# A change to a kernel

A Trainium2 kernel in Tile. Each change is traced through the code before it is run; then its result is given, and at the end why.

## The inputs

The reference program's inputs, by name, type and shape:

~~~text
L0_attn_x: float32 [4, 512, 256]
L0_attn_W_K: float32 [16, 128, 256]
L0_attn_W_Q: float32 [16, 128, 256]
L0_attn_W_V: float32 [16, 128, 256]
L0_attn_W_O: float32 [256, 2048]
L0_ffn_down_w: float32 [256, 128]
L0_ffn_down_b: float32 [128]
L0_ffn_up_w: float32 [128, 256]
L0_ffn_up_b: float32 [256]
L0_ffn_router_w: float32 [256, 8]
L0_ffn_router_b: float32 [8]
L0_ffn_shared_w1: float32 [128, 128]
L0_ffn_shared_b1: float32 [128]
L0_ffn_shared_w2: float32 [128, 128]
L0_ffn_shared_b2: float32 [128]
L0_ffn_core_w: float32 [256, 256]
L0_ffn_core_b: float32 [256]
L0_ffn_e0_w1: float32 [128, 128]
L0_ffn_e0_b1: float32 [128]
L0_ffn_e0_w2: float32 [128, 128]
L0_ffn_e0_b2: float32 [128]
L0_ffn_e1_w1: float32 [128, 256]
L0_ffn_e1_b1: float32 [256]
L0_ffn_e1_w2: float32 [256, 128]
L0_ffn_e1_b2: float32 [128]
L0_ffn_e2_w1: float32 [128, 384]
L0_ffn_e2_b1: float32 [384]
L0_ffn_e2_w2: float32 [384, 128]
L0_ffn_e2_b2: float32 [128]
L0_ffn_e3_w1: float32 [128, 512]
L0_ffn_e3_b1: float32 [512]
L0_ffn_e3_w2: float32 [512, 128]
L0_ffn_e3_b2: float32 [128]
L0_ffn_e4_w1: float32 [128, 128]
L0_ffn_e4_b1: float32 [128]
L0_ffn_e4_w2: float32 [128, 128]
L0_ffn_e4_b2: float32 [128]
L0_ffn_e5_w1: float32 [128, 256]
L0_ffn_e5_b1: float32 [256]
L0_ffn_e5_w2: float32 [256, 128]
L0_ffn_e5_b2: float32 [128]
L0_ffn_e6_w1: float32 [128, 384]
L0_ffn_e6_b1: float32 [384]
L0_ffn_e6_w2: float32 [384, 128]
L0_ffn_e6_b2: float32 [128]
L0_ffn_e7_w1: float32 [128, 512]
L0_ffn_e7_b1: float32 [512]
L0_ffn_e7_w2: float32 [512, 128]
L0_ffn_e7_b2: float32 [128]
L0_c: float32 [4, 256]
L0_wmod: float32 [256, 1536]
~~~

## The kernel

This version passes the check below. Parts that the changes do not touch are left out, as marked.

~~~python
from contextlib import ExitStack
import numpy as np
import concourse.bass as bass
import concourse.tile as tile
from concourse import mybir
from concourse.bass import ts
from concourse.masks import make_causal_mask, make_identity
from concourse._compat import with_exitstack
F32 = mybir.dt.float32
F32R = mybir.dt.float32r
AF = mybir.ActivationFunctionType
ALU = mybir.AluOpType
AX = mybir.AxisListType
PSUM = bass.MemoryType.PSUM
P = 128
B, S, D = 4, 512, 256
H, DH = 16, 128
NT = S // P
DC = D // P
HG = 4
NG = H // HG
L = 128
HID = (128, 256, 384, 512, 128, 256, 384, 512)
E = len(HID)
NCH = sum(HID) // P
COST_LAMBDA = 1e-07
LN_EPS = 1e-05
SCALE = 1.0 / DH**0.5
MASKED = -1e10
BIG = 3e38
ORDER = (3, 2, 0, 6, 4, 5, 1, 7)
WHOLE = (1, 3, 6, 8, 11, 13, 16, 18)
PARTED = tuple(i for i in range(NCH) if i not in WHOLE)
PLACE = tuple(sum(HID[:e]) // P + c for e in ORDER for c in range(HID[e] // P))
def runs(blocks):
    out = []
    for x in blocks:
        if out and x == sum(out[-1]):
            out[-1][1] += 1
        else:
            out.append([x, 1])
    return out
N1, N2 = 0, NCH
UNITS = {
    **{f"first{u}": ([N1 + x for x in PLACE[4 * u : 4 * u + 4]], True) for u in range(NCH // 4)},
    **{
        f"second{u}": ([N2 + PLACE[i] for i in PARTED[4 * u : 4 * u + 4]], True)
        for u in range(len(PARTED) // 4)
    },
    "whole": ([N2 + PLACE[i] for i in WHOLE], False),
    "shared": ([2 * NCH, 2 * NCH + 1], True),
    "up": ([2 * NCH + 2, 2 * NCH + 3], False),
    "core": (list(range(2 * NCH + 4, 2 * NCH + 8)), True),
    "down": ([2 * NCH + 8, 2 * NCH + 9], True),
}
C_B1, C_B2, C_DOWN = 0, NCH + 1, NCH + 1 + E + 1
C_END = C_DOWN + 1
R_ROUTER, R_COST, R_DESC = 2 * D, 2 * D + E, 2 * D + 2 * E
R_END = R_DESC + E
E_AT = (256, 0, 384, 768)
E_STEP = 384
E_END = 1280
R = 32
NB = P // R
PAIR_AT = (0, 4, 7, 9)
PAIRS = 10
X = PAIRS * R
X_LAST = PAIR_AT[NT - 1] * R
LAG = 3
FFN_LAG = 3
FFN_OUT = 6
FFN_CORE = (19, 20)
BEFORE3 = 4
EARLY = 2
LATE_UNITS = (
    ("first3", "wu", 0),
    ("core", "T", 2),
    ("second2", "wu", 4),
    ("first4", "wu", 4),
    ("shared", "aTh", 5),
    ("up", "vf", 6),
)
@with_exitstack
def adaln_attention_moe_kernel(
    ctx: ExitStack,
    tc: tile.TileContext,
    x: bass.AP,
    wqk: bass.AP,
    wv: bass.AP,
    wo: bass.AP,
    wf: bass.AP,
    router: bass.AP,
    cols: bass.AP,
    rows: bass.AP,
    c_t: bass.AP,
    wmod: bass.AP,
    out: bass.AP,
):
    nc = tc.nc
    const = ctx.enter_context(tc.tile_pool(name="const", bufs=1))
    work = ctx.enter_context(tc.tile_pool(name="work", bufs=2))
    small = ctx.enter_context(tc.tile_pool(name="small", bufs=2))
    psum = ctx.enter_context(tc.tile_pool(name="psum", bufs=2, space=PSUM))
    dram = ctx.enter_context(tc.tile_pool(name="dram", bufs=1, space=bass.MemoryType.DRAM))
    def mm3(o, w, m, start: bool, stop: bool):
        (wh, wl), (mh, ml) = w, m
        nc.tensor.matmul(o, lhsT=wl, rhs=mh, start=start, stop=False)
        nc.tensor.matmul(o, lhsT=wh, rhs=ml, start=False, stop=False)
        nc.tensor.matmul(o, lhsT=wh, rhs=mh, start=False, stop=stop)
    def f32(a: bass.AP) -> bass.AP:
        return a.bitcast(F32)
    def rest(eng, lo, full, hi):
        return eng.tensor_tensor(lo, full, f32(hi), ALU.subtract)
    ctx.enter_context(tc.manual_schedule(engines={mybir.EngineType.PE}))
    xs = []
    for b in range(B):
        xs.append(const.tile([P, NT, D], F32, tag=f"x{b}", name=f"x{b}"))
    def load_x(b: int, pieces: int = 1):
        n = NT // pieces
        for i in range(pieces):
            r0 = b * S + i * n * P
            nc.sync.dma_start(
                xs[b][:, i * n : (i + 1) * n, :],
                x[r0 : r0 + n * P, :].rearrange("(t p) d -> p t d", p=P),
            )
    load_x(0, 2)
    cT = const.tile([P, DC, B], F32, tag="cT", name="cT")
    nc.sync.dma_start(cT, c_t.rearrange("(c p) b -> p c b", p=P))
    wm = {}
    def load_wm(n: int):
        for c in range(DC):
            tag = ("zh", "zl")[c]
            wm[n, c] = work.tile([P, 512], F32, tag=tag, name=f"wmod_{n}_{c}", bufs=3)
            nc.sync.dma_start(wm[n, c], wmod[ts(c, P), ts(n, 512)])
    def load_runs(to: bass.AP, src: list):
        at = 0
        for a in src:
            nc.sync.dma_start(to[:, at : at + a.shape[-1]], a)
            at += a.shape[-1]
    def load_unit(src, nm: str, early: bool = False, tag: str = "wu"):
        st = work.tile([P, 512], F32, tag="stage", name=f"st_{nm}")
        src = src if isinstance(src, list) else [src]
        n = sum(a.shape[-1] for a in src)
        st = st[:, :n]
        load_runs(st, src)
        if tag == "wu":
            u = const.tile([P, 2, 512], F32R, tag=tag, name=nm, bufs=10)
        else:
            u = work.tile([P, 2, 512], F32R, tag=tag, name=nm)
        hi, lo = u[:, 0, :n], u[:, 1, :n]
        if early:
            nc.scalar.copy(hi, st)
        else:
            nc.gpsimd.tensor_scalar(hi, st, 1.0, 1.0, ALU.mult, ALU.mult)
        rest(nc.gpsimd, lo, st, hi)
        return hi, lo
    def part(u, at: int, n: int):
        return u[0][:, at : at + n], u[1][:, at : at + n]
    later: dict[int, list] = {}
    wqk_u: dict[int, tuple] = {}
    wv_u: dict[int, tuple] = {}
    wo_u: dict[int, tuple] = {}
    wf_u: dict[str, tuple] = {}
    gb1 = const.tile([P, NCH], F32, tag="gb1", name="gb1")
    gb1p = const.tile([P, NCH, 2], F32R, tag="gb1p", name="gb1p")
    def load_wf(u: str, tag: str = "wu"):
        blocks, in_parts = UNITS[u]
        src = [wf[:, at * P : (at + n) * P] for at, n in runs(blocks)]
        if in_parts:
            wf_u[u] = load_unit(src, f"wf_{u}", tag=tag)
            return
        pool, bufs = (const, 10) if tag == "wu" else (work, 3)
        t = pool.tile([P, len(blocks) * P], F32, tag=tag, name=f"wf_{u}", bufs=bufs)
        load_runs(t, src)
        wf_u[u] = t
    sc_e = small.tile([P, DC, B], F32, bufs=1, tag="silu_e", name="sc_e")
    exp_c = nc.scalar.activation(sc_e, cT, AF.Exp, scale=-1.0)
    nc.vector.tensor_scalar(sc_e, sc_e, 1.0, None, ALU.add)
    nc.vector.reciprocal(sc_e, sc_e)
    sc = small.tile([P, DC, B], F32, bufs=1, tag="silu", name="sc")
    nc.vector.tensor_mul(sc, cT, sc_e)
    ct = const.tile([P, C_END], F32, tag="cols", name="cols")
    nc.gpsimd.dma_start(ct, cols)
    b1 = ct[:, C_B1:C_B2]
    with tc.issue_after(exp_c.ins):
        nc.scalar.activation(gb1, b1[:, :NCH], AF.Gelu)
        nc.scalar.copy(gb1p[:, :, 0], gb1)
    rest(nc.gpsimd, gb1p[:, :, 1], gb1, gb1p[:, :, 0])
    load_wm(0)
    wqk_u[0] = load_unit(wqk[0], "wqk0", True)
    wv_u[0] = load_unit(wv[0], "wv0", True)
    load_wm(1)
    load_wm(2)
    wqk_u[1] = load_unit(wqk[1], "wqk1", True)
    for b in range(1, B):
        load_x(b)
    rt = const.tile([P, R_END - R_ROUTER], F32, tag="rows", name="rows")
    nc.sync.dma_start(rt, rows[R_ROUTER:].partition_broadcast(P))
    router_w = const.tile([P, DC, 2 * E], F32, tag="router", name="router")
    nc.vector.memset(router_w, 0.0)
    nc.sync.dma_start(router_w[:, :, :E], router.rearrange("p (c n) -> p c n", n=E))
    minus_half = const.tile([P, NT], F32, tag="minus_half", name="minus_half")
    nc.gpsimd.memset(minus_half, -0.5)
    ident = const.tile([P, P], F32, tag="ident", name="ident")
    make_identity(nc, ident)
    mask = const.tile([P, NT, P], F32, tag="mask", name="mask")
    nc.vector.memset(mask[:, : NT - 1, :], 0.0)
    make_causal_mask(nc, mask[:, NT - 1, :], mask_val=MASKED)
    maskf = mask.rearrange("p t k -> p (t k)")
    def mod_w(c: int, f: int, n: int) -> bass.AP:
        return wm[f // 512, c][:, f % 512 : f % 512 + n]
    modT = const.tile([P, 8, B], F32, tag="modT", name="modT")
    def modulation(which: int):
        pt = psum.tile([P, 4, B], F32, tag="pj", name=f"pt_mod_{which}", bufs=3)
# ... lines 215 to 226 left out
    gates_d = dram.tile([B, 2, D], F32, tag="gates", name="gates_d")
    def make_gates():
        pm = psum.tile([B, 2, D], F32, tag="pj", name="pm", bufs=3)
# ... lines 230 to 238 left out
        g = work.tile([B, 2, D], F32, tag="kh", name="g_raw")
        nc.scalar.copy(g, pm)
        sgn = work.tile([B, 2, D], F32, tag="kl", name="g_sgn")
        nc.vector.tensor_scalar(sgn, g, 0.0, 2.0, ALU.is_ge, ALU.mult)
        mag = work.tile([B, 2, D], F32, tag="tmp", name="g_mag")
        nc.vector.tensor_scalar(mag, g, -1.0, None, ALU.mult)
        nc.vector.scalar_tensor_tensor(mag, mag, 0.25, g, op0=ALU.max, op1=ALU.max)
        gates = work.tile([B, 2, D], F32, tag="tmp", name="gates")
        nc.vector.scalar_tensor_tensor(gates, sgn, 1.0, mag, op0=ALU.subtract, op1=ALU.mult)
        nc.sync.dma_start(gates_d, gates)
    def gate_rows(b: int, which: int):
        t = const.tile([P, D], F32, tag=f"gate{b}", name=f"gate_{b}_{which}")
        nc.sync.dma_start(t, gates_d[b, which].partition_broadcast(P))
        return t
    def normed(b: int, which: int):
        st = small.tile([P, NT, 6], F32, tag="st", name=f"st_{b}_{which}")
        mv = small.tile([P, NT, 2], F32, tag="mv", name=f"mv_{b}_{which}")
# ... lines 256 to 259 left out
        rstd = small.tile([P, NT], F32, tag="rstd", name=f"rstd_{b}_{which}")
        nc.gpsimd.tensor_scalar(rstd, mv[:, :, 1], LN_EPS, 1.0, ALU.add, ALU.mult)
        nc.gpsimd.tensor_tensor(rstd, rstd, minus_half, ALU.pow)
        xn = work.tile([P, DC, NT, P], F32, tag="xn", name=f"xn_{b}_{which}", bufs=1)
# ... lines 264 to 277 left out
    def modulated(b: int, which: int):
        xn = xns[b, which]
        hi = const.tile([P, DC, S], F32R, tag=f"hTh{b}", name=f"hTh_{b}_{which}")
        lo = const.tile([P, DC, S], F32R, tag=f"hTl{b}", name=f"hTl_{b}_{which}")
        (h2T if which else hT)[b] = hi, lo
        first = not (b or which)
        whole = []
        for c in range(DC):
            ptr = psum.tile([P, S], F32, tag="pj", name=f"ptn_{b}_{which}_{c}", bufs=3)
# ... lines 287 to 301 left out
    def norm_batch(b: int, which: int):
        if which and b > 1:
            with tc.issue_after(recent["hidden"]):
                xns[b, which] = normed(b, which)
            return
        xns[b, which] = normed(b, which)
    def gate_attention(b: int):
        gate_a[b] = gate_rows(b, 0)
    def values(b: int, pr: int, u: int):
        hh, hl = hT[b]
        if u == 0:
            vs[b, pr] = (
                work.tile([P, NT - 1, 2 * DH], F32R, tag="vh", name=f"vh_{b}_{pr}", bufs=3),
                work.tile([P, NT - 1, 2 * DH], F32R, tag="vl", name=f"vl_{b}_{pr}", bufs=3),
                work.tile([P, 2 * DH], F32, tag="vf", name=f"vf_{b}_{pr}", bufs=3),
            )
        vh, vl, vf = vs[b, pr]
        pv = psum.tile([P, 2, 2 * DH], F32, tag="pj", name=f"pv_{b}_{pr}_{u}", bufs=3)
        for t in range(2):
            tok = ts(2 * u + t, P)
            for c in range(DC):
                mm3(
                    pv[:, t, :],
                    (hh[:, c, tok], hl[:, c, tok]),
                    part(wv_u[pr], c * 2 * DH, 2 * DH),
                    c == 0,
                    c == DC - 1,
                )
        n = 2 if u == 0 else 1
        s = slice(2 * u, 2 * u + n)
        nc.scalar.copy(vh[:, s, :], pv[:, :n, :])
        rest(nc.vector, vl[:, s, :], pv[:, :n, :], vh[:, s, :])
        if u:
            nc.scalar.copy(vf, pv[:, 1, :])
    def project(b: int, h: int, w: int):
        hh, hl = hT[b]
        nm = "qk"[w]
        pp = psum.tile([P, S], F32, tag="pj", name=f"p{nm}_{b}_{h}", bufs=3)
        for c in range(DC):
            mm3(
                pp,
                part(wqk_u[h], (DC * w + c) * DH, DH),
                (hh[:, c, :], hl[:, c, :]),
                c == 0,
                c == DC - 1,
            )
        f = 0 if w else P
        first = work.tile([P, P], F32, tag=f"{nm}f", name=f"{nm}f_{b}_{h}")
        hi = work.tile([P, S - f], F32R, tag=f"{nm}h", name=f"{nm}h_{b}_{h}")
        lo = work.tile([P, S - f], F32R, tag=f"{nm}l", name=f"{nm}l_{b}_{h}")
        nc.scalar.copy(first, pp[:, :P])
        nc.scalar.copy(hi, pp[:, f:])
        rest(nc.vector, lo, pp[:, f:], hi)
        return first, hi, lo
    def weights(b: int, h: int, q, k):
        e = work.tile([P, E_END], F32, tag="e", name=f"e_{b}_{h}")
        nm = small.tile([P, NT], F32, tag="nmax", name=f"nmax_{b}_{h}", bufs=4)
        tot = small.tile([P, NT], F32, tag="tot", name=f"tot_{b}_{h}", bufs=4)
        inv = small.tile([P, NT], F32, tag="inv", name=f"inv_{b}_{h}", bufs=4)
        for t in range(NT):
            n = (t + 1) * P
            ps = psum.tile([P, S], F32, tag="sc", name=f"ps_{b}_{h}_{t}")
# ... lines 364 to 386 left out
    def turned(b: int, h: int, e):
        tb = work.tile([P, NB, X], F32, tag="T", name=f"T_{b}_{h}")
        blocks = e.rearrange("p (n i s) -> p n i s", i=NB, s=R)
        to = tb.rearrange("p i (n r) -> p n i r", r=R)
# ... lines 391 to 399 left out
        moved = dram.tile([NB, R, NB, X], F32, tag="moved", name=f"moved_{b}_{h}")
# ... lines 401 to 404 left out
        aT = work.tile([P, NB, X], F32, tag="aT", name=f"aT_{b}_{h}", bufs=3)
        nc.sync.dma_start(aT, moved.rearrange("i s a x -> (i s) a x"))
        return aT
    def parted(b: int, h: int, aT):
        hi = work.tile([P, NB, X_LAST], F32R, tag="aTh", name=f"aTh_{b}_{h}")
        full = aT[:, :, :X_LAST]
        nc.scalar.copy(hi, full)
        lo = full.bitcast(F32R)
        rest(nc.gpsimd, lo, full, hi)
        return hi, lo, aT[:, :, X_LAST:]
    def mixed(b: int, h: int, aT):
        hi, lo, last = aT
        vh, vl, vf = vs[b, h // 2]
        d = ts(h % 2, DH)
        pz = psum.tile([P, NB, NT, R], F32, tag="av", name=f"pz_{b}_{h}", bufs=1)
# ... lines 420 to 423 left out
        zh = work.tile([P, S], F32R, tag="zh", name=f"zh_{b}_{h}", bufs=3)
        zl = work.tile([P, S], F32R, tag="zl", name=f"zl_{b}_{h}", bufs=3)
# ... lines 426 to 433 left out
        return zh, zl
    def pair(a: bass.AP) -> bass.AP:
        return a.unsqueeze(1).to_broadcast([P, 2, a.shape[-1]])
    outs: dict[tuple[int, int], list] = {}
    def project_out(b: int, h: int, z):
        g, j = h // HG, h % HG
        if j == 0:
            outs[b, g] = [
                psum.tile([P, 2, D], F32, tag=f"po{u}", name=f"po_{b}_{g}_{u}", bufs=1)
                for u in range(NT // 2)
            ]
        for u, po in enumerate(outs[b, g]):
# ... lines 446 to 454 left out
            if j == HG - 1:
                tmp = work.tile([P, 2, D], F32, tag="tmp", name=f"tmp_{b}_{g}_{u}")
# ... lines 457 to 461 left out
    def route(b: int):
        n = S // R
        def each(a: bass.AP) -> bass.AP:
            return a.unsqueeze(2).to_broadcast([R, n, E])
        def row(a: bass.AP) -> bass.AP:
            return a.unsqueeze(1).to_broadcast([R, n, E])
        def t2(nm):
            return small.tile([P, n], F32, tag=f"r_{nm}", name=f"r_{nm}_{b}", bufs=1)[:R]
        pl = psum.tile([P, S], F32, tag="pj", name=f"pl_{b}", bufs=3)[:R]
        parts = [(c, a) for c in range(DC) for a in h2T[b]]
        for i, (c, a) in enumerate(parts):
            nc.tensor.matmul(
                pl, lhsT=rw[:, c], rhs=a[:, c, :], start=i == 0, stop=i == len(parts) - 1
            )
        lt = work.tile([P, S], F32, tag="stage", name=f"lt_{b}")[:R]
        nc.vector.transpose(lt, pl)
        lt3 = lt.rearrange("p (j e) -> p j e", e=R)
        lg = small.tile([P, n * E], F32, tag="r_lg", name=f"r_lg_{b}", bufs=1)[:R]
        lg = lg.rearrange("p (j e) -> p j e", e=E)
        nc.vector.tensor_tensor(lg, lt3[:, :, :E], lt3[:, :, E : 2 * E], ALU.add)
        ex, s, hot1, gt = (
            lt[:, i * n * E : (i + 1) * n * E].rearrange("p (j e) -> p j e", e=E) for i in range(4)
        )
        nc.vector.tensor_tensor(lg, lg, row(rbias[:R]), ALU.add)
        m, sm, f, g1, g2 = (t2(nm) for nm in ("m", "sm", "f", "g1", "g2"))
        desc = rt[:R, R_DESC - R_ROUTER : R_DESC - R_ROUTER + E]
        def top(hot):
            nc.vector.tensor_reduce(m, lg, AX.X, ALU.max)
            nc.vector.tensor_tensor(lg, lg, each(m), ALU.subtract)
            nc.vector.scalar_tensor_tensor(s, lg, 0.0, row(desc), op0=ALU.is_ge, op1=ALU.mult)
            nc.vector.tensor_reduce(f, s, AX.X, ALU.max)
            nc.vector.tensor_tensor(hot, s, each(f), ALU.is_equal)
        def exp(to, a, spare):
            if b < 2:
                nc.scalar.activation(to, a, AF.Exp)
                return
            nc.scalar.activation(to, a, AF.Tanh, scale=0.5)
            nc.vector.tensor_scalar(spare, to, -1.0, 1.0, ALU.mult, ALU.add)
            nc.vector.reciprocal(spare, spare)
            nc.vector.scalar_tensor_tensor(to, to, 1.0, spare, op0=ALU.add, op1=ALU.mult)
        top(hot1)
        exp(ex, lg, gt)
        nc.vector.tensor_reduce(sm, ex, AX.X, ALU.add)
        nc.vector.reciprocal(sm, sm)
        nc.vector.scalar_tensor_tensor(lg, hot1, -BIG, lg, op0=ALU.mult, op1=ALU.add)
        top(gt)
        exp(g1, m, g2)
        nc.vector.scalar_tensor_tensor(g1, g1, 1.0, sm, op0=ALU.subtract, op1=ALU.mult)
        last_exps["route"] = nc.scalar.activation(g1, g1, AF.Tanh, scale=-0.5).ins
        nc.vector.tensor_scalar(g2, g1, -0.5, 0.5, ALU.mult, ALU.add)
        nc.vector.tensor_scalar(g1, g1, 0.5, 0.5, ALU.mult, ALU.add)
        nc.vector.tensor_tensor(hot1, hot1, each(g1), ALU.mult)
        nc.vector.tensor_tensor(gt, gt, each(g2), ALU.mult)
        ge = s.rearrange("p j e -> p (j e)")
        nc.vector.tensor_tensor(
            ge.rearrange("p (e j) -> p j e", e=E), hot1, gt, ALU.add
        )
        turned_gt = ex.rearrange("p j e -> p (j e)")
        nc.vector.transpose(turned_gt, ge)
        gates_e = dram.tile([E, S], F32, tag=f"gates_e{b}", name=f"gates_e_{b}")
        nc.sync.dma_start(
            gates_e.rearrange("(k a) (j r) -> (a j) k r", a=R // n, r=R),
            turned_gt.rearrange("p (k r) -> p k r", r=R),
        )
        routed[b] = gates_e
    def w1(i: int):
        return part(wf_u[f"first{i // 4}"], (i % 4) * P, P) if i < NCH else part(
            wf_u["shared"], 0, P
        )
    def w2(i: int):
        if i == NCH:
            return part(wf_u["shared"], P, P)
        if i in WHOLE:
            return wf_u["whole"][:, ts(WHOLE.index(i), P)]
        k = PARTED.index(i)
        return part(wf_u[f"second{k // 4}"], (k % 4) * P, P)
    idle = const.tile([P, E], F32, tag="idle", name="idle")
    cvec = const.tile([P, 1], F32, tag="cvec", name="cvec")
    def idle_output(e: int, mine: list[int]):
        pc = psum.tile([P, 2], F32, tag="pj", name=f"pc_{e}", bufs=3)
        products = []
        for i in mine:
            w = w2(i)
            if i in WHOLE:
                products.append((pc[:, :1], w, gb1[:, PLACE[i] : PLACE[i] + 1]))
            else:
                products += [(pc, a, gb1p[:, PLACE[i], :]) for a in reversed(w)]
        products.sort(key=lambda p: p[0].shape[-1], reverse=True)
        for n, (o, w, m) in enumerate(products):
            nc.tensor.matmul(o, lhsT=w, rhs=m, start=n == 0, stop=n == len(products) - 1)
        if products[0][0] is pc:
            nc.vector.tensor_reduce(idle[:, e : e + 1], pc, AX.X, ALU.add)
        else:
            nc.vector.tensor_copy(idle[:, e : e + 1], pc[:, :1])
    def constant():
        b2s = small.tile([P, 2], F32, tag="b2s", name="b2s", bufs=1)
        nc.vector.tensor_reduce(b2s[:, :1], ct[:, C_B2 : C_B2 + E], AX.X, ALU.add)
        nc.vector.scalar_tensor_tensor(
            b2s[:, :1], ct[:, C_B2 + E : C_B2 + E + 1], 0.1, b2s[:, :1], op0=ALU.mult, op1=ALU.add
        )
        nc.vector.tensor_reduce(b2s[:, 1:], idle, AX.X, ALU.add)
        nc.vector.tensor_tensor(cvec, b2s[:, :1], b2s[:, 1:], ALU.add)
    def output_bias():
        out_b = work.tile([P, 2, D], F32, tag="tmp", name="out_b")
        nc.sync.dma_start(
            out_b.rearrange("p k d -> p (k d)"), rows[:R_ROUTER].partition_broadcast(P)
        )
        obias = const.tile([P, D], F32, tag="mask", name="obias")
        nc.gpsimd.tensor_tensor(obias, out_b[:, 0, :], out_b[:, 1, :], ALU.add)
        return obias
    begun: dict[int, mybir.Instruction] = {}
    def before_chunks(b: int):
        hh, hl = h2T[b]
        pd = psum.tile([P, S], F32, tag="pj", name=f"pd_{b}", bufs=3)
        for c in range(DC):
            mm3(pd, part(wf_u["down"], c * L, L), (hh[:, c, :], hl[:, c, :]), c == 0, c == DC - 1)
        with ExitStack() as after:
            for i in last_exps.values() if b == 0 else ():
                after.enter_context(tc.issue_after(i))
            nc.scalar.activation(pd, pd, AF.Gelu, bias=ct[:, C_DOWN : C_DOWN + 1])
        ghh = work.tile([P, S], F32R, tag="vh", name=f"ghh_{b}", bufs=3)
        ghl = work.tile([P, S], F32R, tag="vl", name=f"ghl_{b}", bufs=3)
        nc.vector.tensor_copy(ghh, pd)
        begun[b] = rest(nc.vector, ghl, pd, ghh).ins
        return ghh, ghl
    prepared: dict[int, tuple] = {}
    HALVES = (slice(0, S // 2), slice(S // 2, S))
    class Mixture:
        def __init__(self, b: int):
            self.b = b
            self.hidden_in = prepared[b]
            self.oacc = work.tile([P, S], F32, tag="kh", name=f"oacc_{b}")
            self.gx = [
                work.tile([P, DC, S], F32R, tag="aT", name=f"gx{k}_{b}", bufs=3) for k in "hl"
            ]
            self.parted = 0
            self.accs = {}
            self.spreads = {}
            self.pys = []
            experts = (*ORDER, E)
            self.place = {e: b * (E + 1) + p for p, e in enumerate(experts)}
            self.order = [
                (e, c, n)
# ... lines 605 to 609 left out
        def first(self, k: int, at: int):
            b = self.b
            e, c, n = self.order[k]
            if e < E and c == 0:
                self.spreads[e] = work.tile(
                    [P, S], F32, tag="spread", name=f"spread_{b}_{e}", bufs=2
                )
                nc.sync.dma_start(self.spreads[e], routed[b][e].partition_broadcast(P))
            third = b and at % 3 == 2
            ph = psum.tile(
                [P, S], F32, tag="av" if third else "sc", name=f"ph_{b}_{k}", bufs=1 if third else 2
            )
            mm3(ph, w1(k), self.hidden_in, True, True)
            bias = b1[:, NCH:] if e == E else b1[:, PLACE[k] : PLACE[k] + 1]
            if k in WHOLE:
                tag = "aTh" if b and WHOLE.index(k) % 3 == 2 else "qh"
                hid = work.tile([P, S], F32, tag=tag, name=f"hid_{b}_{k}")
                recent["hidden"] = nc.scalar.activation(
                    hid, ph, AF.Gelu, bias=bias
                ).ins
                return k, hid
            hid = work.tile([P, S], F32, tag="e", name=f"hid_{b}_{k}")
            nc.scalar.activation(hid, ph, AF.Gelu, bias=bias)
            self.parted += 1
            tag = "v" if self.parted % 4 == 3 else "z"
            ah = work.tile([P, S], F32R, tag=f"{tag}h", name=f"ah_{b}_{k}", bufs=3)
            al = work.tile([P, S], F32R, tag=f"{tag}l", name=f"al_{b}_{k}", bufs=3)
            if e == E:
                nc.scalar.activation(ah, hid, AF.Copy, scale=0.1)
                nc.vector.scalar_tensor_tensor(
                    al, hid, 0.1, f32(ah), op0=ALU.mult, op1=ALU.subtract
                )
            else:
                recent["hidden"] = nc.scalar.copy(ah, hid).ins
                recent["parted"] = rest(nc.vector, al, hid, ah).ins
            return k, (ah, al)
        def second(self, k: int, act, s: slice = slice(0, S)):
            b = self.b
            e, c, n = self.order[k]
            if c == 0:
                mine = (b or self.place[e] > 3) and s.start == 0
                self.accs[e, s.start] = psum.tile(
                    [P, s.stop - s.start],
                    F32,
                    tag=f"po{self.place[e] % 2}" if mine else "pj",
                    name=f"acc_{b}_{e}_{s.start}",
                    bufs=1 if mine else 3,
                )
            acc = self.accs[e, s.start]
            if k in WHOLE:
                nc.tensor.matmul(acc, lhsT=w2(k), rhs=act[:, s], start=c == 0, stop=c == n - 1)
            else:
                mm3(acc, w2(k), [a[:, s] for a in act], c == 0, c == n - 1)
            if c == n - 1:
                if b == 0 and e < E:
                    idle_output(e, list(range(k - n + 1, k + 1)))
                self.expert(e, s)
        def expert(self, e: int, s: slice):
            b, acc, oacc = self.b, self.accs[e, s.start], self.oacc
            if e == E:
                if s.start == 0:
                    self.oF = work.tile([P, S], F32, tag="kl", name=f"oF_{b}")
                nc.vector.scalar_tensor_tensor(
                    self.oF[:, s], acc, cvec, oacc[:, s], op0=ALU.add, op1=ALU.add
                )
                return
            to = oacc
            if e != self.start:
                to = work.tile([P, S], F32, tag="kl", name=f"part_{b}_{e}")
            nc.vector.scalar_tensor_tensor(
                to, acc, idle[:, e : e + 1], self.spreads[e], op0=ALU.subtract, op1=ALU.mult
            )
            if e != self.start:
                recent["added"] = nc.gpsimd.tensor_tensor(oacc, oacc, to, ALU.add).ins
        def gelu_inputs(self):
            hh, hl = h2T[self.b]
            gxh, gxl = self.gx
            hF = work.tile([P, DC, S], F32, tag="T", name=f"h2F_{self.b}")
            for c in range(DC):
                nc.gpsimd.tensor_tensor(hF[:, c, :], f32(hh[:, c, :]), f32(hl[:, c, :]), ALU.add)
                nc.scalar.activation(hF[:, c, :], hF[:, c, :], AF.Gelu)
                nc.gpsimd.tensor_scalar(gxh[:, c, :], hF[:, c, :], 1.0, 1.0, ALU.mult, ALU.mult)
                rest(nc.gpsimd, gxl[:, c, :], hF[:, c, :], gxh[:, c, :])
        def gate_bias(self, obias):
            b = self.b
            self.gate = gate_rows(b, 1)
            gbias = work.tile([P, D], F32, tag="vf", name=f"gbias_{b}", bufs=3)
            nc.gpsimd.tensor_tensor(gbias, obias, self.gate, ALU.mult)
            for u in range(NT // 2):
                xu = xs[b][:, 2 * u : 2 * u + 2, :]
                nc.gpsimd.tensor_tensor(xu, xu, pair(gbias), ALU.add)
        def core(self, u: int):
            py = psum.tile([P, 2, D], F32, tag="pj", name=f"py_{self.b}_{u}", bufs=3)
            self.pys.append(py)
            gxh, gxl = self.gx
            for t in range(2):
                tok = ts(2 * u + t, P)
                for c in range(DC):
                    mm3(
                        py[:, t, :],
                        (gxh[:, c, tok], gxl[:, c, tok]),
                        part(wf_u["core"], c * D, D),
                        c == 0 and t == 0,
                        False,
                    )
        def outputs(self, us=range(NT // 2)):
            b = self.b
            for u in us:
                py = self.pys[u]
                y = work.tile([P, 2, D], F32, tag="tmp", name=f"y_{b}_{u}")
                xu = xs[b][:, 2 * u : 2 * u + 2, :]
                r0 = b * S + 2 * u * P
                for t in range(2):
                    tok = ts(2 * u + t, P)
                    nc.tensor.matmul(
                        py[:, t, :], lhsT=self.oF[:, tok], rhs=wf_u["up"], start=False, stop=t == 1
                    )
                if b < B - 1:
                    nc.vector.tensor_tensor(y, py, pair(self.gate), ALU.mult)
                    nc.gpsimd.tensor_tensor(y, y, xu, ALU.add)
                    nc.sync.dma_start(
                        out[r0 : r0 + 2 * P, :].rearrange("(t p) d -> p t d", p=P), y
                    )
                else:
                    for t in range(2):
                        nc.vector.tensor_tensor(y[:, t, :], py[:, t, :], self.gate, ALU.mult)
                        eng = nc.vector if u else nc.gpsimd
                        eng.tensor_tensor(y[:, t, :], y[:, t, :], xu[:, t, :], ALU.add)
                        nc.sync.dma_start(out[r0 + t * P : r0 + (t + 1) * P, :], y[:, t, :])
    def all_ffn():
        going = []
        at = 0
        before = None
        for b in range(B):
            m = Mixture(b)
            for k in range(NCH + 1):
                begun = m.first(k, at)
                if len(going) == FFN_LAG:
                    mm, done_k, act = going.pop(0)
                    halves = mm.b == B - 1 and mm.order[done_k][0] == mm.last
                    for s in HALVES if halves else (slice(0, S),):
                        mm.second(done_k, act, s)
                going.append((m, *begun))
                at += 1
                if k == FFN_OUT and before:
                    before.outputs()
                if k == 10:
                    with tc.issue_after(recent["added"]):
                        m.gelu_inputs()
                if at == NCH + FFN_LAG:
                    constant()
                if b == 0 and k == 12:
                    obias = output_bias()
                if k == (3 if b else 14):
                    with tc.issue_after(recent["added"]):
                        m.gate_bias(obias)
                if b + 1 < B:
                    if k == 16:
                        prepared[b + 1] = before_chunks(b + 1)
                    if k in FFN_CORE:
                        m.core(len(m.pys))
                yield
            before = m
        m.core(0)
        *others, (_, *args) = going
        for _, *a in others:
            m.second(*a)
        m.core(1)
        for s in HALVES:
            m.second(*args, s)
        m.outputs()
        yield
# ... lines 782 to 785 left out
        for _ in modulated(0, 0):
# ... lines 787 to 790 left out
    N = len(order)
    waiting = []
    done = []
    begun_norms = []
    def modulate(b: int, which: int):
        m = modulated(b, which)
        next(m)
        begun_norms.append(m)
    def end_norm():
        for m in begun_norms:
            next(m)
        begun_norms.clear()
    def finish(n: int, b: int, h: int, z):
        project_out(b, h, z)
        if h == H - 1:
            later.setdefault(n + 1, []).append((norm_batch, b, 1))
            later.setdefault(n + 3 + (b > 1) + (BEFORE3 - 1) * (b > 2), []).append((modulate, b, 1))
            later.setdefault(n + 4 + (b > 1) + (BEFORE3 - 1) * (b > 2), []).append((route, b))
    def part_one(k: int):
        b, h, aT = waiting[k]
        waiting[k] = b, h, parted(b, h, aT)
    b, h = order[0]
    q, k = project(b, h, 0), project(b, h, 1)
    values(b, h // 2, 0)
    ctx.enter_context(tc.issue_after(recent["norm"]))
    rw = const.tile([P, DC, R], F32R, tag="rw", name="rw")
# ... lines 817 to 820 left out
    rbias = const.tile([P, E], F32, tag="rbias", name="rbias")
# ... lines 822 to 826 left out
    for n, (b, h) in enumerate(order):
        scores = weights(b, h, q, k)
        nb, nh = order[n + 1] if n + 1 < N else (None, None)
        next(scores)
        _, least, *_ = next(scores)
        if n < HG * (B - 1):
            if h == 0:
                with tc.issue_after(least):
                    norm_batch(b + 1, 0)
            if h == 2:
                modulate(b + 1, 0)
        if b == 0 and h < HG:
            if h + 2 < HG:
                wqk_u[h + 2] = load_unit(wqk[h + 2], f"wqk{h + 2}")
            if h == 0:
                wv_u[1] = load_unit(wv[1], "wv1")
            if h in (1, 2):
                wo_u[h - 1] = load_unit(wo[h - 1], f"wo{h - 1}")
        for f, *args in later.pop(n, ()):
            f(*args)
        if nb is not None:
            q = project(nb, nh, 0)
        next(scores)
        if nb is not None:
            k = project(nb, nh, 1)
        end_norm()
        e, _, exp, by_sum = next(scores)
        if len(waiting) > 1:
            part_one(-2)
        if h % 2 == 0:
            values(b, h // 2, 1)
        elif nb is not None:
            values(nb, nh // 2, 0)
        else:
            last_exps["head"] = exp
            prepared[0] = before_chunks(0)
        if done:
            finish(n, *done.pop())
        if len(waiting) == LAG:
            db, dh, aT = waiting.pop(0)
            done.append((db, dh, mixed(db, dh, aT)))
        with ExitStack() as after:
            if nb is None:
                after.enter_context(tc.issue_after(begun[0]))
            waiting.append((b, h, turned(b, h, e)))
        with tc.issue_after(by_sum):
            if b == B - 1 and h + HG < H:
                wqk_u[h + HG] = load_unit(wqk[h + HG], f"wqk{h + HG}")
                if h % 2 == 0:
                    wv_u[(h + HG) // 2] = load_unit(wv[(h + HG) // 2], f"wv{(h + HG) // 2}")
            if b == 0 and h >= HG and h % 2 == 0:
                wo_u[h // 2] = load_unit(wo[h // 2], f"wo{h // 2}")
            if b == B - 1 and h + HG >= H:
                for u in (
                    ("down", "first0"),
                    ("whole", "second0"),
                    ("first1",),
                    ("first2", "second1"),
                )[h + HG - H]:
                    load_wf(u)
    steps = all_ffn()
    for _ in range(EARLY):
        next(steps)
    with tc.issue_after(recent["z"]):
        part_one(-2)
    n = N
    going = True
    while going:
        for f, *args in later.pop(n, ()):
# ... lines 896 to 899 left out
        if waiting:
            db, dh, aT = waiting.pop(0)
            done.append((db, dh, mixed(db, dh, aT)))
        if n == N:
            with tc.issue_after(recent["z"]):
                part_one(-1)
        for u, tag, at in LATE_UNITS:
            if at == n - N:
                with tc.issue_after(by_sum):
                    load_wf(u, tag)
        for _ in range(2 if n - N <= LAG else 3):
            going = next(steps, True) is None
        n += 1
def kernel(**inputs):
# ... lines 914 to 916 left out
    def chunked(w):
        return w.reshape(-1, P, w.shape[1]).transpose(1, 0, 2).reshape(P, -1)
    def heads(w):
        return w.reshape(H, DH, DC, P).transpose(0, 3, 2, 1)
# ... lines 921 to 925 left out
    w1 = np.concatenate(firsts, axis=1)
    w2 = np.concatenate([chunked(w) for w in seconds], axis=1)
    full = NCH * P
# ... lines 929 to 966 left out
    for name, v in packed.items():
        v = np.ascontiguousarray(v)
        arrays[f"in_{name}"] = v
        args.append(
            nc.dram_tensor(
# ... lines 972 to 974 left out
    args.append(nc.dram_tensor("out_0", (B * S, D), F32, kind="ExternalOutput").ap())
# ... lines 976 to 980 left out
~~~

## The check

Each version is built for the chip and then run in the instruction-level simulator with its race detector on. The run must end, and the outputs must be finite and agree with the reference within bounds. A version can fail by a data race, a semaphore race, a deadlock, NaN or inf, wrong values, a read of memory that it has not written, or a refusal by the build. The simulator fills memory that was never written with NaN and refuses most reads of bytes that still belong to an earlier tile. Tile gives a tile its slot at its first write; tiles of one tag take their slots in the order in which the code first writes them, while other ready work may be reordered; a deadlock over slots is found when the kernel is built. The race detector takes semaphore waits and drains, with what follows from them, as order. Queue order serves between TensorE's matmuls and transposes, except in the row-tile case below; on another engine it does not order a compute instruction's write after an earlier compute instruction's read, whatever the distance. It also counts as data races, when nothing orders them, two engines on one PSUM bank and 32-partition quadrant, reads included; two matmuls from different row tiles of one tiling mode into one bank and quadrant; and two Pool instructions in which different Q7 cores both read or both write the same 16 partitions, the cores being counted from each operand's start partition. A wait on an engine's compute instruction covers its earlier compute instructions. Most reads of SBUF or PSUM bytes last written under another tensor's name are refused, padding included.

## Change 1, to the kernel above

~~~diff
--- before.py
+++ after.py
@@ -66,18 +66,21 @@
 PAIRS = 10
 X = PAIRS * R
 X_LAST = PAIR_AT[NT - 1] * R
+LAST_USE = {f"second{u}": PARTED[4 * u + 3] for u in range(len(PARTED) // 4)}
 LAG = 3
 FFN_LAG = 3
 FFN_OUT = 6
 FFN_CORE = (19, 20)
 BEFORE3 = 4
 EARLY = 2
+TO_PART = tuple(u for u, (_, in_parts) in UNITS.items() if in_parts)
+PART_AT = (17, 19, *range(20, 28), 33)
 LATE_UNITS = (
     ("first3", "wu", 0),
-    ("core", "T", 2),
-    ("second2", "wu", 4),
+    ("second2", "aTh", 2),
     ("first4", "wu", 4),
-    ("shared", "aTh", 5),
+    ("core", "wu", 4),
+    ("shared", "T", 5),
     ("up", "vf", 6),
 )
 @with_exitstack
@@ -137,17 +140,11 @@
         for a in src:
             nc.sync.dma_start(to[:, at : at + a.shape[-1]], a)
             at += a.shape[-1]
-    def load_unit(src, nm: str, early: bool = False, tag: str = "wu"):
+    def load_unit(src, nm: str, early: bool = False):
         st = work.tile([P, 512], F32, tag="stage", name=f"st_{nm}")
-        src = src if isinstance(src, list) else [src]
-        n = sum(a.shape[-1] for a in src)
-        st = st[:, :n]
-        load_runs(st, src)
-        if tag == "wu":
-            u = const.tile([P, 2, 512], F32R, tag=tag, name=nm, bufs=10)
-        else:
-            u = work.tile([P, 2, 512], F32R, tag=tag, name=nm)
-        hi, lo = u[:, 0, :n], u[:, 1, :n]
+        nc.sync.dma_start(st, src)
+        u = const.tile([P, 2, 512], F32R, tag="wu", name=nm, bufs=10)
+        hi, lo = u[:, 0], u[:, 1]
         if early:
             nc.scalar.copy(hi, st)
         else:
@@ -162,17 +159,39 @@
     wo_u: dict[int, tuple] = {}
     wf_u: dict[str, tuple] = {}
     gb1 = const.tile([P, NCH], F32, tag="gb1", name="gb1")
-    gb1p = const.tile([P, NCH, 2], F32R, tag="gb1p", name="gb1p")
+    parts_d: dict[str, bass.AP] = {}
+    wf_t: dict[str, bass.AP] = {}
+    def wf_runs(u: str):
+        return [wf[:, at * P : (at + n) * P] for at, n in runs(UNITS[u][0])]
+    def part_wf(u: str):
+        n = len(UNITS[u][0]) * P
+        st = work.tile([P, 512], F32, tag="stage", name=f"st_wf_{u}")[:, :n]
+        load_runs(st, wf_runs(u))
+        d = parts_d[u] = dram.tile([P, 3, n], F32, tag=f"wfp_{u}", name=f"wfp_{u}")
+        if u.startswith("second"):
+            nc.sync.dma_start(d[:, 2, :], st)
+        hi = work.tile([P, 512], F32R, tag="stage", name=f"hi_wf_{u}")[:, :n]
+        nc.scalar.copy(hi, st)
+        nc.sync.dma_start(d[:, 0, :], f32(hi))
+        rest(nc.gpsimd, st.bitcast(F32R), st, hi)
+        nc.sync.dma_start(d[:, 1, :], st)
     def load_wf(u: str, tag: str = "wu"):
         blocks, in_parts = UNITS[u]
-        src = [wf[:, at * P : (at + n) * P] for at, n in runs(blocks)]
-        if in_parts:
-            wf_u[u] = load_unit(src, f"wf_{u}", tag=tag)
+        n = len(blocks) * P
+        pool, bufs = (const, 10) if tag == "wu" else (work, 3 if tag == "vf" else 2)
+        if not in_parts:
+            wf_u[u] = pool.tile([P, n], F32, tag=tag, name=f"wf_{u}", bufs=bufs)
+            load_runs(wf_u[u], wf_runs(u))
             return
-        pool, bufs = (const, 10) if tag == "wu" else (work, 3)
-        t = pool.tile([P, len(blocks) * P], F32, tag=tag, name=f"wf_{u}", bufs=bufs)
-        load_runs(t, src)
-        wf_u[u] = t
+        t = wf_t[u] = pool.tile([P, 2, 512], F32, tag=tag, name=f"wf_{u}", bufs=bufs)
+        wf_u[u] = t[:, 0, :n].bitcast(F32R), t[:, 1, :n].bitcast(F32R)
+        if u.startswith("second"):
+            nc.sync.dma_start(t[:, 1, :n], parts_d[u][:, 2, :])
+        else:
+            load_parts(u)
+    def load_parts(u: str):
+        n = len(UNITS[u][0]) * P
+        nc.sync.dma_start(wf_t[u][:, :, :n], parts_d[u][:, :2, :])
     sc_e = small.tile([P, DC, B], F32, bufs=1, tag="silu_e", name="sc_e")
     exp_c = nc.scalar.activation(sc_e, cT, AF.Exp, scale=-1.0)
     nc.vector.tensor_scalar(sc_e, sc_e, 1.0, None, ALU.add)
@@ -184,8 +203,6 @@
     b1 = ct[:, C_B1:C_B2]
     with tc.issue_after(exp_c.ins):
         nc.scalar.activation(gb1, b1[:, :NCH], AF.Gelu)
-        nc.scalar.copy(gb1p[:, :, 0], gb1)
-    rest(nc.gpsimd, gb1p[:, :, 1], gb1, gb1p[:, :, 0])
     load_wm(0)
     wqk_u[0] = load_unit(wqk[0], "wqk0", True)
     wv_u[0] = load_unit(wv[0], "wv0", True)
@@ -492,8 +509,8 @@
             nc.vector.tensor_reduce(f, s, AX.X, ALU.max)
             nc.vector.tensor_tensor(hot, s, each(f), ALU.is_equal)
         def exp(to, a, spare):
-            if b < 2:
-                nc.scalar.activation(to, a, AF.Exp)
+            if b == 0:
+                last_exps["route"] = nc.scalar.activation(to, a, AF.Exp).ins
                 return
             nc.scalar.activation(to, a, AF.Tanh, scale=0.5)
             nc.vector.tensor_scalar(spare, to, -1.0, 1.0, ALU.mult, ALU.add)
@@ -507,7 +524,7 @@
         top(gt)
         exp(g1, m, g2)
         nc.vector.scalar_tensor_tensor(g1, g1, 1.0, sm, op0=ALU.subtract, op1=ALU.mult)
-        last_exps["route"] = nc.scalar.activation(g1, g1, AF.Tanh, scale=-0.5).ins
+        nc.scalar.activation(g1, g1, AF.Tanh, scale=-0.5)
         nc.vector.tensor_scalar(g2, g1, -0.5, 0.5, ALU.mult, ALU.add)
         nc.vector.tensor_scalar(g1, g1, 0.5, 0.5, ALU.mult, ALU.add)
         nc.vector.tensor_tensor(hot1, hot1, each(g1), ALU.mult)
@@ -528,31 +545,25 @@
         return part(wf_u[f"first{i // 4}"], (i % 4) * P, P) if i < NCH else part(
             wf_u["shared"], 0, P
         )
-    def w2(i: int):
+    def w2(i: int, b: int):
         if i == NCH:
             return part(wf_u["shared"], P, P)
         if i in WHOLE:
             return wf_u["whole"][:, ts(WHOLE.index(i), P)]
         k = PARTED.index(i)
+        if b == 0:
+            return wf_t[f"second{k // 4}"][:, 1, ts(k % 4, P)]
         return part(wf_u[f"second{k // 4}"], (k % 4) * P, P)
     idle = const.tile([P, E], F32, tag="idle", name="idle")
     cvec = const.tile([P, 1], F32, tag="cvec", name="cvec")
     def idle_output(e: int, mine: list[int]):
-        pc = psum.tile([P, 2], F32, tag="pj", name=f"pc_{e}", bufs=3)
-        products = []
-        for i in mine:
-            w = w2(i)
-            if i in WHOLE:
-                products.append((pc[:, :1], w, gb1[:, PLACE[i] : PLACE[i] + 1]))
-            else:
-                products += [(pc, a, gb1p[:, PLACE[i], :]) for a in reversed(w)]
-        products.sort(key=lambda p: p[0].shape[-1], reverse=True)
-        for n, (o, w, m) in enumerate(products):
-            nc.tensor.matmul(o, lhsT=w, rhs=m, start=n == 0, stop=n == len(products) - 1)
-        if products[0][0] is pc:
-            nc.vector.tensor_reduce(idle[:, e : e + 1], pc, AX.X, ALU.add)
-        else:
-            nc.vector.tensor_copy(idle[:, e : e + 1], pc[:, :1])
+        pc = psum.tile([P, 1], F32, tag="pj", name=f"pc_{e}", bufs=3)
+        for n, i in enumerate(mine):
+            at = PLACE[i]
+            nc.tensor.matmul(
+                pc, lhsT=w2(i, 0), rhs=gb1[:, at : at + 1], start=n == 0, stop=n == len(mine) - 1
+            )
+        nc.vector.tensor_copy(idle[:, e : e + 1], pc)
     def constant():
         b2s = small.tile([P, 2], F32, tag="b2s", name="b2s", bufs=1)
         nc.vector.tensor_reduce(b2s[:, :1], ct[:, C_B2 : C_B2 + E], AX.X, ALU.add)
@@ -621,8 +632,10 @@
             )
             mm3(ph, w1(k), self.hidden_in, True, True)
             bias = b1[:, NCH:] if e == E else b1[:, PLACE[k] : PLACE[k] + 1]
-            if k in WHOLE:
+            if k in WHOLE or (not b and k < NCH):
                 tag = "aTh" if b and WHOLE.index(k) % 3 == 2 else "qh"
+                if not b:
+                    tag = ("qh", "e")[k % 2]
                 hid = work.tile([P, S], F32, tag=tag, name=f"hid_{b}_{k}")
                 recent["hidden"] = nc.scalar.activation(
                     hid, ph, AF.Gelu, bias=bias
@@ -656,13 +669,15 @@
                     bufs=1 if mine else 3,
                 )
             acc = self.accs[e, s.start]
-            if k in WHOLE:
-                nc.tensor.matmul(acc, lhsT=w2(k), rhs=act[:, s], start=c == 0, stop=c == n - 1)
+            if k in WHOLE or (not b and k < NCH):
+                nc.tensor.matmul(acc, lhsT=w2(k, b), rhs=act[:, s], start=c == 0, stop=c == n - 1)
             else:
-                mm3(acc, w2(k), [a[:, s] for a in act], c == 0, c == n - 1)
+                mm3(acc, w2(k, b), [a[:, s] for a in act], c == 0, c == n - 1)
             if c == n - 1:
                 if b == 0 and e < E:
                     idle_output(e, list(range(k - n + 1, k + 1)))
+                    for u in [u for u, at in LAST_USE.items() if k - n < at <= k]:
+                        load_parts(u)
                 self.expert(e, s)
         def expert(self, e: int, s: slice):
             b, acc, oacc = self.b, self.accs[e, s.start], self.oacc
@@ -844,6 +859,8 @@
                 wo_u[h - 1] = load_unit(wo[h - 1], f"wo{h - 1}")
         for f, *args in later.pop(n, ()):
             f(*args)
+        if n in PART_AT:
+            part_wf(TO_PART[PART_AT.index(n)])
         if nb is not None:
             q = project(nb, nh, 0)
         next(scores)
~~~

### Trace

1. The hunks, in order.
- Constants: `LAST_USE`, `TO_PART` and `PART_AT` are new. In `LATE_UNITS`, second2 moves to tag aTh at 2, core to wu at 4, shared to T at 5.
- `load_unit`: loses its list and tag forms; wu only.
- `gb1p` removed. `part_wf` writes hi, lo (and a raw copy for second units) to DRAM tiles `wfp_*` through tag stage. `load_wf` and `load_parts` read them back into F32 tiles `[P, 2, 512]`, viewed as F32R.
- The ACT copy and Pool subtract that built `gb1p` are removed.
- `route`: Exp only for b == 0; `last_exps["route"]` moves onto it.
- `w2(i, b)`: for b == 0 returns raw F32 columns. `idle_output` uses a `[P, 1]` PSUM tile.
- `first`/`second`: batch 0 experts use whole F32 `hid`, tags qh and e in turn; `load_parts` follows the last raw use.
- Main loop: `part_wf` at the n of `PART_AT`.

2. Constants. `NCH` = (1+2+3+4)·2 = 20, so there are five first units. `PARTED` = 0, 2, 4, 5, 7, 9, 10, 12, 14, 15, 17, 19, so there are three second units. With shared, core and down, `TO_PART` has 11 names. `PART_AT` has 2 + 8 + 1 = 11 entries, so `PART_AT.index(n)` is always in range. first0 is parted at n = 17, second0 at 23, core at 27, down at 33. The first read is `load_wf("down")` at b = 3, h = 12. The printed conditions (`n < HG * (B - 1)`, h == 0 starts the next batch) fit an order of groups, then batches, then four heads, which puts that read at n = 60. Every `parts_d` key exists by then.

3. `part_wf`, first trip, first0. `load_runs(st, ...)` fills 512 columns; `nc.scalar.copy(hi, st)` rounds into the second stage tile; `d[:, 0, :]` takes `f32(hi)`; `rest(nc.gpsimd, st.bitcast(F32R), st, hi)` writes the remainder over st elementwise; `d[:, 1, :]` takes st. Can the raw copy of a second unit see the remainder? `d[:, 2, :]` is a read of st traced before the in-place write, so Tile makes the Pool write wait for that DMA. The DMA page of the Trainium skill says queues give no such order and only the completion semaphore does; Tile emits that wait. Both DMA ends are F32, so no cast occurs on the sync queue, which that page would forbid.

4. Stage slots. The tag has two. One call holds st and hi; the next st waits until one of the two is released. Each tile waits only for earlier tiles. For n in 17–33, `load_unit` runs at b = 3 (28–31) and at even h of b = 0 (16, 18, 32), outside `PART_AT`. `route` starts much later. No cycle.

5. Read back. For first, shared, core and down, `t[:, :, :n]` receives `d[:, :2, :]`; for n = 256 both sides are `[128, 2, 256]`. Plane 2 is read only for second units and written only for them. The views `t[:, 0, :n].bitcast(F32R)` name the same tile that the DMA writes, so the first matmul waits for it. The values were rounded by ACT and Pool before storage, and the copy keeps their bits. Whether the builder asks that an F32R matmul operand's last writer be an F32R instruction, the Trainium skill does not say; this remains a risk under H.

6. Raw plane replaced by parts: is any batch 0 reader later than the overwrite? The order gives experts chunks 0–3, 4–6, 7, 8–10, 11, 12–13, 14–15, 16–19. `LAST_USE` is 5, 12, 19. At k = 6, n = 3: 3 < 5 <= 6 loads second0; at k = 13: 11 < 12 <= 13 loads second1; at k = 19: 15 < 19 <= 19 loads second2. `idle_output` runs just before the load and covers that expert; earlier experts are finished. The DMA waits on those matmuls through the tile. Batch 1 reads second0 from `second(0)` at its step 3, after the load in code. The question closes.

7. wu slots. At the end: down, first0, whole, second0, first1, first2, second1, first3 = 8, plus wo6 and wo7 = 10. At trip 4 first4 and core come in. Head 63 is mixed on trip 2, and its projection belongs to the next trip by the pattern of `done`; part of that loop is left out. Core takes the place that second2 had in the count, so 10 still suffices.

8. aTh and T. Tiles need 4096 B; aTh slots are 4·288·4 = 4608 B, T slots 4·320·4 = 5120 B. Head 63's `parted` takes head 61's slot after `mixed` on trip 0. second2 on trip 2 takes head 62's, released by trip 1's `mixed`. It then stays, leaving one slot for `hid` at k = 6 and 13 of later batches, as shared did. In T, h2F_0 is made at k = 10 (trip 4), shared on trip 5 in the other slot, and h2F_1 reuses h2F_0's. First use of second2 is `second(14)` at step 17, of shared at step 20; both lie after their loads.

9. Batch 0 `hid` slots. `first(k)` precedes `second(k - 3)`, so k, k-1, k-2, k-3 are live: two per parity, matching two slots in qh and in e. Does the last chunk break this? k = 20 also takes e while 17 and 19 are live. Its Gelu waits for `second(17)`, which PE issues after the mm3 of `first(20)`. `second(17)` needs only `hid_0_17` and an accumulator already open, so it runs and frees the slot. At batch 1, k = 0, the e slot is either that of hid 20, freed after its split, or that of hid 19, freed by `second(19)` one step later. Before it PE needs only ph_1_0 and ph_1_1, whose sc slots depend on the Gelus of 19 and 20. This stalls but closes no loop.

10. Tags and keys. `"aTh" if b and WHOLE.index(k)` short-circuits for b = 0, so a parted k raises nothing. `recent["parted"]` is no longer set in batch 0; no printed line reads it, and parts of `modulated` and the final loop are left out, so nothing is concluded.

11. Numbers and PSUM. In `second`, batch 0 uses F32 weights and activations in one matmul per chunk; k = 20 still uses `mm3`. `pc` `[P, 1]` starts with `start=n == 0`, and VectorE copies it out after the group as one 4-byte column. The PSUM page of the Trainium skill says a first matmul clears its whole bank's bits; `pc` has its own pj tile, so no other group loses its own. Later batches subtract an idle made from full weights rather than the same parts, a difference at the size of the split's remainder error.

12. `route`. Batch 1 takes the Tanh form already used for b >= 2: arguments are at most 0, so 1 - tanh lies between 1 and 2 and the reciprocal is finite. `last_exps["route"]` exists because `route(0)` precedes `before_chunks(0)` at the last head.

13. Weighing. No certain fault follows. The riskiest new access is the overwrite of raw second weights by `load_parts(u)`; it is closed by the placement after `idle_output` with `k - n < at <= k`, and by Tile's tracking of tile t. What remains is a possible builder refusal of F32R operands brought by DMA, and the unseen reader of `recent["parted"]`. The forecast is a pass.

Verdict before the run: it passes the check (chance of passing: 71 in 100).

### Result

The version passed the check. It also gave the right result on a Trainium2 chip.

## Why change 1 passed

A near version deadlocked:

~~~text
DeadlockException: Deadlock detected!
Tile h2F_1_9074 (needed by I-9077, InstTensorTensor from kernel.py::708) is waiting for a slot of tag 'T' of pool 'work' (bufs=2); all of that tag's slots are held by wf_core_8532, wf_first4_8452.
Tile spread_2_2_9312 (needed by I-9313, InstDMACopy from kernel.py::608) is waiting for a slot of tag 'spread' of pool 'work' (bufs=2); all of that tag's slots are held by spread_1_7_9153, spread_2_3_9255.
If the tiles on a line above must be live at the same time, raise bufs= for their tag or give some of them another tag.
  line 1010, in kernel: with tile.TileContext(nc, schedule_with_timeline_sim=True) as tc:
~~~

From that version to this one (the hunks that bear on the fault; 12 others are left out):

~~~diff
--- before.py
+++ after.py
@@ -73,10 +74,12 @@
 BEFORE3 = 4
 EARLY = 2
+TO_PART = tuple(u for u, (_, in_parts) in UNITS.items() if in_parts)
+PART_AT = (17, 19, *range(20, 28), 33)
 LATE_UNITS = (
     ("first3", "wu", 0),
-    ("first4", "T", 0),
-    ("core", "T", 2),
-    ("second2", "wu", 4),
-    ("shared", "wu", 4),
+    ("second2", "aTh", 2),
+    ("first4", "wu", 4),
+    ("core", "wu", 4),
+    ("shared", "T", 5),
     ("up", "vf", 6),
 )
@@ -694,22 +699,11 @@
         def gelu_inputs(self):
             hh, hl = h2T[self.b]
-            full = work.tile(
-                [P, DC, S], F32, tag="T" if self.b else "aT", name=f"h2F_{self.b}", bufs=3 - (self.b > 0)
-            )
-            if self.b:
-                self.gx = [
-                    work.tile([P, DC, S], F32R, tag="aT", name=f"gx{k}_{self.b}", bufs=3)
-                    for k in "hl"
-                ]
-            else:
-                self.gx = full
+            gxh, gxl = self.gx
+            hF = work.tile([P, DC, S], F32, tag="T", name=f"h2F_{self.b}")
             for c in range(DC):
-                fc = full[:, c, :]
-                nc.gpsimd.tensor_tensor(fc, f32(hh[:, c, :]), f32(hl[:, c, :]), ALU.add)
-                nc.scalar.activation(fc, fc, AF.Gelu)
-                if self.b:
-                    gxh, gxl = self.gx
-                    nc.gpsimd.tensor_scalar(gxh[:, c, :], fc, 1.0, 1.0, ALU.mult, ALU.mult)
-                    rest(nc.gpsimd, gxl[:, c, :], fc, gxh[:, c, :])
+                nc.gpsimd.tensor_tensor(hF[:, c, :], f32(hh[:, c, :]), f32(hl[:, c, :]), ALU.add)
+                nc.scalar.activation(hF[:, c, :], hF[:, c, :], AF.Gelu)
+                nc.gpsimd.tensor_scalar(gxh[:, c, :], hF[:, c, :], 1.0, 1.0, ALU.mult, ALU.mult)
+                rest(nc.gpsimd, gxl[:, c, :], hF[:, c, :], gxh[:, c, :])
         def gate_bias(self, obias):
             b = self.b
~~~

The rule comes from the message: a tile waits until a slot of its tag is released, and `T` of pool `work` has `bufs=2`. It could most easily have broken where a resident weight meets the per-batch scratch `hF`, tag `"T"`, in `gelu_inputs`. `("shared", "T", 5)` is the only `LATE_UNITS` row with `"T"`, and `shared` is read in every batch, so one slot stays for `h2F_0`, then `h2F_1`, and so on.

The near version had `("first4", "T", 0)` and `("core", "T", 2)`, both read to the last batch. It placed `h2F_0` in `aT`, so batch 0 passed; `h2F_1` then asked for `T`, and the message names `wf_core_8532` and `wf_first4_8452` as holders.

The `spread` line likely follows. Without `h2F_1` there is no `gx` for `m.core`, called at `FFN_CORE` = 19 and 20. TensorE is under `manual_schedule`, so the later `second(19)` of batch 1 stays blocked and `spread_1_7_9153` is never released.

In the passing version `first4` and `core` go to `wu` on trip 4, filling its ten slots, and `second2` goes to `aTh`. The kernel before the change kept only `core` in `T`, which protected it in the same way.

The trace in hindsight. The forecast was right. Step 8 decided it: `shared` holds one `T` slot and `h2F_1` reuses that of `h2F_0`. Step 13 ranked the `load_parts` overwrite as riskier, though the near run broke on `T`. Recounted: k = 10 falls on trip 4; `wu` holds 8 + 2 = 10; the last raw uses are 5, 12 and 19. One slip: step 4 lists n = 16 among the `load_unit` calls for n in 17–33, though 16 lies outside that range; 16 is not in `PART_AT` either, so its conclusion stands. The result settles step 5's doubt only for these F32R operands, brought by DMA from the DRAM tiles `wfp_*`, and step 10's about `recent["parted"]`. Step 2 inferred the head order and step 7 the projection of head 63 from partly left-out lines.

To carry over. When weights that stay to the last batch move to another tag, count the permanent holders of that tag against its bufs, and check that enough slots remain for the tiles the tag still takes per batch that must be live at the same time, from the second batch on too.
